# A change to a kernel

A Trainium2 kernel in raw Bass. Each change is traced through the code before it is run; then its result is given, and at the end why.

## The inputs

From the reference program:

~~~python
kernel_name = 'mk_xattn_ffn_d2_seqx_r4_08d087'
~~~

The reference program's inputs, by name, type and shape:

~~~text
x: float32 [8, 112, 256]
ctx_512: float32 [8, 375, 128]
L0_xattn_Wq: float32 [256, 256]
L0_xattn_bq: float32 [256]
L0_xattn_Wk: float32 [128, 256]
L0_xattn_bk: float32 [256]
L0_xattn_Wv: float32 [128, 256]
L0_xattn_bv: float32 [256]
L0_ffn_gate_W: float32 [8, 256]
L0_ffn_W_gate: float32 [8, 1024, 256]
L0_ffn_W_up: float32 [8, 1024, 256]
L0_ffn_W_down: float32 [8, 256, 1024]
L1_xattn_Wq: float32 [256, 256]
L1_xattn_bq: float32 [256]
L1_xattn_Wk: float32 [128, 256]
L1_xattn_bk: float32 [256]
L1_xattn_Wv: float32 [128, 256]
L1_xattn_bv: float32 [256]
L1_xattn_Wo: float32 [256, 256]
L1_xattn_bo: float32 [256]
L1_ffn_w1: float32 [8, 1024, 256]
L1_ffn_w2: float32 [8, 256, 512]
L1_ffn_router_w: float32 [8, 256]
~~~

## The kernel

This version passes the check below. Parts that the changes do not touch are left out, as marked.

~~~python
from contextlib import ExitStack
import concourse.bass as bass
from concourse import mybir
ALU = mybir.AluOpType
ACT = mybir.ActivationFunctionType
F32 = mybir.dt.float32
F16 = mybir.dt.float16
I32 = mybir.dt.int32
U32 = mybir.dt.uint32
AX = mybir.AxisListType
ds = bass.ds
B, T, D = 8, 112, 256
KEYS, C = 375, 128
KC, NKC = 125, 3
KD = D // 128
E = 8
TOPK = 2
HEADS, DK = 16, 16
HP = 4
NTOK = B * T
SLOTS = 128
TILES = (NTOK * TOPK + E * (SLOTS - 1)) // SLOTS
CPE = NTOK // SLOTS
FC = 256
PHASES = (1024 // FC, 512 // FC)
EW = KD * 2 * FC + (FC // 128) * D
WSCALE = 256.0
EPS = 1e-5
NB = 4
SINK_ITERS, SINK_EPS = 20, 0.05
SINK_SEGS = 3
SINK_TURNS = (SINK_ITERS - 2) // SINK_SEGS
assert SINK_SEGS * SINK_TURNS + 2 == SINK_ITERS
class Chain:
    def __init__(self, eng, sem):
        self.eng, self.sem, self.base, self.n = eng, sem, 0, 0
    def __call__(self, ins):
        self.n += 1
        ins.then_inc(self.sem, 1)
        self.eng.wait_ge(self.sem, self.base + self.n)
    def enter(self, i, per, start):
        self.base, self.n = start + i * per, 0
    def leave(self, per, trips, start):
        assert self.n == per, (self.n, per)
        self.base, self.n = start + trips * per, 0
    @property
    def now(self):
        return self.base + self.n
class Step:
    def __init__(self, i, k):
        self.i, self.k = i, k
    def __add__(self, n):
        return self.i * 4 + (self.k + n)
    @property
    def at(self):
        return self + 0
class Batch:
    def __init__(self, i, k):
        self.i, self.k = i, k
    def __add__(self, n):
        return Batch(self.i, self.k + n)
def count(b, per, n):
    if isinstance(b, Batch):
        assert b.k * per + n >= 0
        return b.i * (2 * per) + (b.k * per + n)
    return b * per + n
def parity(b):
    return (b.k if isinstance(b, Batch) else b) % 2
TAIL = {0: "rcT", 3: "wo", 12: "xnT2", 14: "logits"}
NEXT = {1: "v0", 5: "xnT1", 6: "v1", 7: "q", 8: "k0", 9: "k1", 10: "k2", 11: "k3"}
BOTH = {**TAIL, **NEXT}
def unit_count(b, kind, name):
    order = [kind[h] for h in sorted(kind)]
    if isinstance(b, Batch) or b in range(1, B):
        first = count(b, len(BOTH), 2 * len(NEXT) - len(BOTH))
    else:
        first = {-1: 0, 0: len(NEXT), B: B * len(BOTH) - len(TAIL)}[b]
    return first + order.index(name)
def norm_count(b, second):
    if second:
        return count(b, 2, 2 * B + 4) if isinstance(b, Batch) or b < B - 2 else 2 * B + b + B + 1
    return count(b, 2, 2 * B - 1) if isinstance(b, Batch) or b > 1 else 2 * B + b + 1
def unit_bank(kind, name):
    return 6 + [kind[h] for h in sorted(kind)].index(name) % 2
def slot3(h):
    return 1 if h == HEADS - 1 else h % 3
def before3(h):
    return {0: -4, 1: -1, 2: -2, HEADS - 1: HEADS - 3}.get(h, h - 3)
def build(nc, a):
    ctx = ExitStack()
    with ctx:
        def sb(name, shape, dt=F32):
            return ctx.enter_context(nc.sbuf_tensor(name, shape, dt))
        sems = {}
        def S(name):
            if name not in sems:
                sems[name] = ctx.enter_context(nc.semaphore(name))
            return sems[name]
        pb = [ctx.enter_context(nc.psum_tensor(f"bank{i}", [128, 512], F32)) for i in range(8)]
        pall = None
        xg_dram = nc.dram_tensor("expert_rows", [TILES * SLOTS, D], F32, kind="Internal").ap()
        ys_dram = nc.dram_tensor("expert_results", [TILES * SLOTS, D], F32, kind="Internal").ap()
# ... lines 103 to 113 left out
        bq0 = sb("bq0", [128, KD])
        bk0 = sb("bk0", [128, KD])
        bv0 = sb("bv0", [T, D])
        fold = sb("fold", [128, 2 * C + 4])
        wq1 = sb("wq1", [128, KD, HP * 128])
        wk1 = sb("wk1", [C, HP * 128])
        wv1 = sb("wv1", [C, D])
        wo1 = sb("wo1", [128, HP, D])
        bq1 = sb("bq1", [128, HP])
        bq1s = sb("bq1s", [128, HP])
        bk1 = sb("bk1", [128, HP])
        lowrow = sb("lowrow", [128, 1])
        bv1 = sb("bv1", [128, HP])
        bo1 = sb("bo1", [T, D])
        router = sb("router", [128, 2, KD, E])
# ... lines 129 to 174 left out
        REGION = 10752
        region = sb("region", [128, REGION])
        XT = TILES * KD * 128
# ... lines 178 to 182 left out
        def carve(p, *dims):
            n = 1
            for v in dims:
                n *= v
            v = region[0:p, at[0]:at[0] + n]
            at[0] += n
            assert at[0] <= REGION, at
            if len(dims) == 1:
                return v
            names = "abcd"[:len(dims)]
            return v.rearrange(f"p ({' '.join(names)}) -> p {' '.join(names)}",
                               **{k: d for k, d in zip(names[1:], dims[1:])})
        def carve16(p, *dims):
            n = 1
            for v in dims:
                n *= v
            v = carve(p, (n + 1) // 2).bitcast(F16)[:, 0:n]
            names = "abcd"[:len(dims)]
            return v.rearrange(f"p ({' '.join(names)}) -> p {' '.join(names)}",
                               **{k: d for k, d in zip(names[1:], dims[1:])})
        NP = 4
        probs = carve(T, NP, KEYS)
        both = at[0]
# ... lines 206 to 210 left out
        upd0 = carve(T, NB, D)
        wq0T = carve(128, KD, D)
        wk0T = carve(128, KD, C)
        wv0 = carve(C, D)
        at[0] = both
        kst = carve16(128, 2 * HP, KEYS)
# ... lines 217 to 220 left out
        qlo = carve16(128, 2 * HP, T)
        v1h = carve16(KC, 2 * NKC, HEADS, 2, DK)
        eThi = carve16(KC, 3, NKC * T)
        eTlo = carve16(KC, 3, NKC * T)
        rce = carve(T, HEADS * 2 * DK)
        rcT = carve(128, HP * T)
        catT = carve(128, HP * T)
        nb1 = carve(T, HEADS)
        rs1 = carve(T, 2, HEADS)
        rc1 = carve(T, HEADS)
        def bc(ap, shape):
            return ap.to_broadcast(shape) if hasattr(ap, "to_broadcast") else ap.broadcast(shape)
        block = ctx.enter_context(nc.Block())
        NPH = sum(PHASES)
        def w_src(c0):
            return a["wst"][:, c0]
        def rows_in(eng, lay):
            eng.wait_ge(S("scattered"), 16 * TOPK * B * (lay + 1))
            n = TILES // 3
            for part in range(3):
                eng.dma_start(yacc[:, part * n:(part + 1) * n, :],
                              xg_dram.rearrange("(s p) d -> p s d", p=SLOTS)[:, part * n:(part + 1) * n, :]
                              ).then_inc(S(f"rows_in{part}"), 16)
        def results(eng, lay):
            eng.wait_ge(S("y_acc"), TILES * sum(PHASES[:lay + 1]))
            eng.dma_start(ys_dram.rearrange("(s p) d -> p s d", p=SLOTS), yacc).then_inc(S("ys_out"), 16)
        @block.sync
        def _(sp):
            sp.dma_start(x[:], a["x"].rearrange("b t d -> t b d")).then_inc(S("x_in"), 16)
            for dst, src in ((wq0T, "wq0T"), (wk0T, "wk0T"), (wv0, "wv0"), (bq0, "bq0"), (bk0, "bk0"),
                             (bv0, "bv0"), (wq1, "wq1"), (wk1, "wk1"), (wv1, "wv1"), (wo1, "wo1"),
                             (bq1, "bq1"), (bk1, "bk1"), (bv1, "bv1"), (bo1, "bo1"), (router, "router"), (lowrow, "lowrow")):
                sp.dma_start(dst[:], a[src]).then_inc(S("weights_in"), 16)
            def ctx_in(i, u, wait):
                if wait is not None:
                    sp.wait_ge(S("k_sb"), wait * HP)
                sp.dma_start(ctT[:, u, :], a["ctxT"][:, ds(i * 2 + u, 1), :].rearrange("p o k -> p (o k)")
                             ).then_inc(S(f"ctx_in{u}"), 16)
            def ctx0_in(b):
                if b >= NB:
                    sp.wait_ge(S("z_ps"), b - NB + 1)
                sp.dma_start(ct0[:, b % NB, :], a["ctxT"][:, b, :]).then_inc(S(f"ctx0_in{b % NB}"), 16)
                sp.dma_start(ctN[:, b % NB, :, :], a["ctxN"][:, b, :, :]).then_inc(S(f"ctx0_in{b % NB}"), 16)
            def chunk_in(c, v, wait):
                if wait is not None:
                    sp.wait_ge(S("w_hi"), wait * 2)
                    sp.wait_ge(S("w_lo"), wait * 2)
                sp.dma_start(stage[:, v, :], a["wst"][:, ds(c, 1), :].rearrange("p o n -> p (o n)")
                             ).then_inc(S(f"w_in{v}"), 16)
            for b in range(NB):
                ctx0_in(b)
            for c in range(E // 2):
                chunk_in(c, c % 2, c - 1 if c >= 2 else None)
            for b in range(NB, B):
                ctx0_in(b)
            for c in range(E // 2, E):
                chunk_in(c, c % 2, c - 1)
            for u in range(2):
                ctx_in(0, u, None)
            rows_in(sp, 0)
            with sp.Fori(E // 2, (PHASES[0] + 1) * E // 2) as i:
                for v in range(2):
                    chunk_in(i * 2 + v, v, i * 2 + v - 1)
            results(sp, 0)
            with sp.Fori(1, 4) as i:
                for u in range(2):
                    ctx_in(i, u, i * 2 - 1 + u)
            rows_in(sp, 1)
            with sp.Fori((PHASES[0] + 1) * E // 2, NPH * E // 2) as i:
                for v in range(2):
                    chunk_in(i * 2 + v, v, i * 2 + v - 1)
            results(sp, 1)
            for b in range(0, B, 2):
                sp.wait_ge(S("x_done"), b + 2)
                sp.dma_start(a["out"][b:b + 2].rearrange("b t d -> t b d"), x[:, b:b + 2, :]
                             ).then_inc(S("out_done"), 16)
            sp.wait_ge(S("out_done"), 16 * B // 2)
        @block.gpsimd
        def _(pool):
# ... lines 300 to 322 left out
            def root(n, u):
                pool.wait_ge(S("var_ready"), n)
                pool.tensor_tensor(rstd[:, u, :], vare[:, u, :], mhalf[:], ALU.pow
                                   ).then_inc(S("rstd_ready"), 1)
            def widen(n):
                pool.wait_ge(S("rc_ready"), n)
                pool.tensor_tensor(rce[:].rearrange("p (h d) -> p h d", h=HEADS),
                                   rc1[:].unsqueeze(2).to_broadcast([T, HEADS, 2 * DK]),
                                   ones[0:T, 0:2 * DK].unsqueeze(1).to_broadcast([T, HEADS, 2 * DK]),
                                   ALU.mult).then_inc(S("rc_wide"), 1)
            def gather(b):
                for k in range(TOPK):
                    pool.indirect_dma_start(
                        out=yg[:, k, b, :], out_offset=None, in_=ys_dram,
                        in_offset=bass.IndirectOffsetOnAxis(ap=slot[:, k, b:b + 1], axis=0),
                    ).then_inc(S(f"gathered{b}"), 16)
            def q_halves(b):
                u = parity(b)
                pool.wait_ge(S("q_in"), count(b, 1, 1))
                pool.tensor_tensor(qhi[:, u * HP:(u + 1) * HP, :], qf[:], ones[:, 0:1].unsqueeze(2).to_broadcast(
                    [128, HP, T]), ALU.mult).then_inc(S("q_hi"), 1)
                pool.wait_ge(S("q_hi"), count(b, 1, 1))
                pool.tensor_tensor(qlo[:, u * HP:(u + 1) * HP, :], qf[:], qhi[:, u * HP:(u + 1) * HP, :],
                                   ALU.subtract).then_inc(S("q_sb"), 1)
            def k_halves(b, m):
                pool.wait_ge(S("k_in"), count(b, HP, m + 1))
                if isinstance(b, Batch) or b or m:
                    pool.wait_ge(S("k_sb"), count(b, HP, m))
                pool.tensor_tensor(kmh[:], kf[:, m, :], lowrow[:].to_broadcast([128, KEYS]), ALU.mult
                                   ).then_inc(S("k_hi"), 1)
                pool.wait_ge(S("k_hi"), count(b, HP, m + 1))
                pool.tensor_tensor(kst[:, parity(b) * HP + m, :], kf[:, m, :], kmh[:], ALU.subtract
                                   ).then_inc(S("k_sb"), 1)
            for lay in range(2):
# ... lines 357 to 388 left out
                for k in range(TOPK):
                    for b in range(B):
                        pool.indirect_dma_start(
                            out=xg_dram, out_offset=bass.IndirectOffsetOnAxis(ap=slot[:, k, b:b + 1], axis=0),
                            in_=xn[:, b, :], in_offset=None).then_inc(S("scattered"), 16)
                pool.wait_ge(S("ys_out"), 16 * (lay + 1))
                if lay == 1:
                    for b in range(B):
                        gather(b)
        def pipeline(A, Bf, Cf, extra=None, eng=None):
            def step(s, par):
                A(s, par, None)
                Bf(Step(s.i, s.k - 1) if isinstance(s, Step) else s - 1, 1 - par)
                Cf(Step(s.i, s.k - 2) if isinstance(s, Step) else s - 2, par)
            A(0, 0, 0)
            A(1, 1, 1)
            Bf(0, 0)
            for s in (2, 3):
                step(s, s % 2)
            with eng.Fori(0, 4) as i:
                for q in range(4):
                    step(Step(i, 4 + q), q % 2)
                    if extra is not None:
                        extra(i, q // 2, q % 2)
            step(TILES - 1, 0)
            last = TILES - 1
            Bf(last, last % 2)
            Cf(last - 1, (last - 1) % 2)
            Cf(last, last % 2)
        @block.tensor
        def _(pe):
            pe.wait_ge(S("weights_in"), 16 * 16)
            pe.wait_ge(S("const"), 7)
            pe.wait_ge(S("pool_step"), 4)
            f = pb[7]
            for k in range(KD):
                for e in range(KD):
                    pe.matmul(f[:, k * C:(k + 1) * C], wq0T[:, e, k * 128:(k + 1) * 128], wk0T[:, e, :],
                              start=(e == 0), stop=(e == KD - 1))
            for e in range(KD):
                pe.matmul(f[:, 2 * C:2 * C + 1], wk0T[:, e, :], bq0[:, e:e + 1], start=(e == 0), stop=(e == 1))
            for k in range(KD):
                for e in range(KD):
                    pe.matmul(f[:, 2 * C + 1 + k:2 * C + 2 + k], wq0T[:, e, k * 128:(k + 1) * 128],
                              bk0[:, e:e + 1], start=(e == 0), stop=(e == 1))
            for e in range(KD):
                last = pe.matmul(f[:, 2 * C + 3:2 * C + 4], bq0[:, e:e + 1].to_broadcast([128, 128]),
                                 bk0[:, e:e + 1], start=(e == 0), stop=(e == 1))
            for m in range(HP):
                last = pe.matmul(pb[6][0:T, 0:D], bv1[:, m:m + 1].to_broadcast([128, T]), wo1[:, m, :],
                                 start=(m == 0), stop=(m == HP - 1))
            last.then_inc(S("fold_ps"), 1)
            pe.wait_ge(S("fold_sb"), 1)
            def turn(lay, i, half):
                for u in range(NB):
                    n = i * (2 * NB) + (half * NB + u + 1)
                    pe.wait_ge(S("ln_ready"), n)
                    for k in range(KD):
                        last = pe.transpose(pb[u][:, k * T:(k + 1) * T], xnb[:, u, k * 128:(k + 1) * 128],
                                            ident[0:T, 0:T])
                    last.then_inc(S("xnT_ps"), 1)
            def route(lay, i):
                for u in range(NB):
                    pe.wait_ge(S("xnT_sb"), i * (2 * NB) + (NB + u + 1))
                    for k in range(KD):
                        last = pe.matmul(pb[u][0:T, 256:256 + E], xnT[:, u, k, :], router[:, lay, k, :],
                                         start=(k == 0), stop=(k == 1))
                    last.then_inc(S("logit_ps"), 1)
            with pe.Fori(0, B // NB) as i:
# ... lines 458 to 489 left out
                for u in range(NB):
                    n = i * NB + (u + 1)
                    pe.wait_ge(S("z_sb"), n)
                    pe.matmul(pb[u][0:T, 0:D], zT[:, u, :], wv0[:], start=True, stop=True
                              ).then_inc(S("o_ps"), 1)
                turn(0, i, 1)
                route(0, i)
            def routing(lay):
                if lay == 0:
                    pe.wait_ge(S("cmax_part"), 1)
                    pe.transpose(pb[0][0:E, 0:T], cc[:], ident[0:T, 0:T]).then_inc(S("cmaxT"), 1)
                    pe.wait_ge(S("cdiag_ready"), 1)
                    pe.matmul(pb[1][0:T, 0:E], ones[0:E, 0:T], cdiag[:], start=True, stop=True
                              ).then_inc(S("cmax_all"), 1)
                    def colsum(n):
                        pe.wait_ge(S("colpart"), n)
                        pe.matmul(pb[0][0:T, 0:E], ones[0:T, 0:T], cl[:], start=True, stop=True
                                  ).then_inc(S("colsum"), 1)
                    colsum(1)
                    colsum(2)
                    with pe.Fori(0, SINK_SEGS) as j:
                        for k in range(SINK_TURNS):
                            colsum(j * SINK_TURNS + (3 + k))
                pe.wait_ge(S("mask_ready"), lay + 1)
                rank = pb[2][0:T, 0:B * E]
                pe.matmul(rank, lower16[:], m1h[:].rearrange("p b e -> p (b e)"), start=True, stop=False)
                for b in range(B - 1):
                    later = B - 1 - b
                    pe.matmul(pb[2][0:T, (b + 1) * E:B * E].rearrange("p (b e) -> p b e", e=E), ones16[:],
                              msk[:, b:b + 1, :].to_broadcast([T, later, E]), start=False, stop=False)
                pe.matmul(rank, lower16[:], m2h[:].rearrange("p b e -> p (b e)"), start=False, stop=True)
                for b in range(B):
                    last = pe.matmul(pb[3][0:T, 0:E], ones16[:], msk[:, b, :], start=(b == 0),
                                     stop=(b == B - 1))
                last.then_inc(S("rank_ps"), 1)
            def experts(lay):
                for s in range(TILES):
                    g0 = lay * TILES + s
                    pe.wait_ge(S(f"rows_in{s // (TILES // 3)}"), 16 * (lay + 1))
                    if s >= 8:
                        pe.wait_ge(S("xT_sb"), g0 - 7)
                    for k in range(KD):
                        last = pe.transpose(pb[s % 8][:, k * 128:(k + 1) * 128],
                                            yacc[:, s, k * 128:(k + 1) * 128], ident[:])
                    last.then_inc(S("rows_turned"), 1)
                pe.wait_ge(S("xT_sb"), TILES * (lay + 1))
                pe.wait_ge(S("te_ready"), lay + 1)
                regs = [pe.alloc_register(f"expert_at{lay}{q}") for q in range(4)]
                def expert_at(s):
                    return regs[(s.k if isinstance(s, Step) else s) % 4]
                for p in range(PHASES[lay]):
                    ph = sum(PHASES[:lay]) + p
                    G = ph * TILES
                    w = ph % 2
                    pe.wait_ge(S("w_lo"), (ph + 1) * E * 2)
                    pe.wait_ge(S("w_hi"), (ph + 1) * E * 2)
                    def gate_up(s, par, first):
                        pe.reg_load(expert_at(s), te[0:1, ds(s + 0, 1)])
                        off = pe.snap(expert_at(s), min_val=0, max_val=(E - 1) * EW)
                        if first is None:
                            pe.wait_ge(S("h_ready"), s + (G - 1))
                        elif G:
# ... lines 552 to 559 left out
                    def st_at(st, s, k):
                        if isinstance(s, int):
                            return st[:, s, k, :]
                        return st[:, ds(s.at, 1), k, :].rearrange("p o n -> p (o n)")
                    def turn_h(s, par):
                        pe.wait_ge(S("h_ready"), s + (G + 1))
                        if G or not isinstance(s, int) or s >= 2:
                            pe.wait_ge(S("hT_lo"), s + (G - 1))
                        for k in range(FC // 128):
                            last = pe.transpose(pb[2 + par][:, k * 128:(k + 1) * 128],
                                                hh[:, par, k * 128:(k + 1) * 128], ident[:])
                        last.then_inc(S("hT_ps"), 1)
                    def down(s, par):
                        off = pe.snap(expert_at(s), min_val=0, max_val=(E - 1) * EW)
                        pe.wait_ge(S("hT_lo"), s + (G + 1))
                        if G or not isinstance(s, int) or s >= 2:
                            pe.wait_ge(S("y_acc"), s + (G - 1))
                        n = 0
                        for k in range(FC // 128):
                            for st, mvg in ((hThi, whi), (hThi, wlo), (hTlo, whi)):
                                last = pe.matmul(pb[4 + par][:, 0:D], st[:, par, k, :],
                                                 mvg[:, w, ds(off + KD * 2 * FC + k * D, D)],
                                                 start=(n == 0), stop=(n == 3 * (FC // 128) - 1))
                                n += 1
                        last.then_inc(S("y_ps"), 1)
                    pipeline(gate_up, turn_h, down, eng=pe)
            routing(0)
            experts(0)
            def taken(name, of):
                if name in ("xnT1", "xnT2"):
                    pe.wait_ge(S("xnT_sb"), norm_count(of, int(name == "xnT2")))
                elif name == "q":
                    pe.wait_ge(S("q_in"), count(of, 1, 1))
                elif name in ("v0", "v1"):
                    pe.wait_ge(S("v_sb"), count(of, 2, 1 + int(name == "v1")))
                elif name[0] == "k":
                    pe.wait_ge(S("k_in"), count(of, HP, int(name[1]) + 1))
                elif name == "rcT":
                    pe.wait_ge(S("rcT_sb"), count(of, 1, 1))
                elif name == "wo":
                    pe.wait_ge(S("wo_used"), count(of, 1, 1))
                else:
                    pe.wait_ge(S("la_ready"), count(of, 1, B + 1))
            def unit(b, kind, name, of):
# ... lines 604 to 619 left out
                elif name == "q":
                    pe.wait_ge(S("xnT_sb"), norm_count(of, 0))
                    for m in range(HP):
                        for k in range(KD):
                            last = pe.matmul(w[:, m * T:(m + 1) * T], wq1[:, k, m * 128:(m + 1) * 128],
                                             xnT[:, 0, k, :], start=(k == 0), stop=(k == 1))
                elif name in ("v0", "v1"):
# ... lines 627 to 665 left out
            def turn_p(b, h):
                pe.wait_ge(S("e_ready"), count(b, HEADS, h + 1))
                if isinstance(b, Batch) or b > 0 or h >= 2:
                    pe.wait_ge(S("eT_lo"), count(b, HEADS, h - 1))
                for j in range(NKC):
                    last = pe.transpose(pb[3 + h % 2][0:KC, j * T:(j + 1) * T],
                                        probs[:, h % NP, j * KC:(j + 1) * KC], ident[0:T, 0:T])
                last.then_inc(S("eT_ps"), 1)
            def values(b, h):
# ... lines 675 to 687 left out
                last.then_inc(S("av_ps"), 1)
            def heads(b, kind, first=False, final=False):
                for h in range(HEADS):
                    if h + 2 < HEADS:
# ... lines 692 to 718 left out
        def _(act):
            def xnT_out(lay, i, half):
                for u in range(NB):
                    n = i * (2 * NB) + (half * NB + u + 1)
                    act.wait_ge(S("xnT_ps"), n)
                    nc.scalar.copy(xnT[:, u, :, :].rearrange("p k t -> p (k t)"), pb[u][:, 0:KD * T]
                                   ).then_inc(S("xnT_sb"), 1)
                    if half:
                        nc.scalar.copy(xn[:, ds(i * NB + u, 1), :].rearrange("p o d -> p (o d)"), xnb[:, u, :]
                                       ).then_inc(S("xn_kept"), 1)
            def w_hi(c, v, m, half):
                act.wait_ge(S(f"w_in{v}"), m * 16 + 16)
                nc.scalar.mul(whi[:, c[0], ds(c[1] * EW + half * (EW // 2), EW // 2)],
                              stage[:, v, half * (EW // 2):(half + 1) * (EW // 2)], WSCALE
                              ).then_inc(S("w_hi"), 1)
            with act.Fori(0, B // NB) as i:
                def chunk_hi(c):
                    for half in range(2):
                        w_hi((0, i * (E // 2) + c), c % 2, i * 2 + c // 2, half)
# ... lines 738 to 754 left out
            def routing(lay):
                lv = la[:].rearrange("p b e -> p (b e)")
                pv = pi[:].rearrange("p b e -> p (b e)")
                n = S("act_in")
                if lay == 1:
                    act.wait_ge(n, 5 + 2 * 3 + 1)
                    nc.scalar.activation(pv, lv, ACT.Exp).then_inc(S("act_out"), 1)
                    return
                act.wait_ge(n, 1)
                nc.scalar.activation(pv, lv, ACT.Exp).then_inc(S("act_out"), 1)
                act.wait_ge(n, 2)
                nc.scalar.activation(rl[:], rr[:], ACT.Ln).then_inc(S("act_out"), 1)
                act.wait_ge(n, 3)
                nc.scalar.activation(pv, lv, ACT.Exp).then_inc(S("act_out"), 1)
                act.wait_ge(n, 4)
                nc.scalar.activation(cc[:], pb[0][0:T, 0:E], ACT.Ln).then_inc(S("act_out"), 1)
                act.wait_ge(n, 5)
                nc.scalar.activation(pv, lv, ACT.Exp).then_inc(S("act_out"), 1)
                with act.Fori(0, SINK_SEGS) as i:
                    act.wait_ge(n, i * 2 + 6)
                    nc.scalar.activation(rl[:], rr[:], ACT.Ln).then_inc(S("act_out"), 1)
                    nc.scalar.activation(tmp[:, 0, :], cc[:], ACT.Ln).then_inc(S("act_out"), 1)
                    act.wait_ge(n, i * 2 + 7)
                    nc.scalar.activation(pv, lv, ACT.Exp).then_inc(S("act_out"), 1)
            def experts(lay):
                for s in range(TILES):
                    g0 = lay * TILES + s
                    act.wait_ge(S("rows_turned"), g0 + 1)
                    nc.scalar.copy(xThi[:, s, :, :].rearrange("p k n -> p (k n)"), pb[s % 8][:, 0:KD * 128]
                                   ).then_inc(S("xT_hi"), 1)
                for p in range(PHASES[lay]):
                    ph = sum(PHASES[:lay]) + p
                    G = ph * TILES
                    def silu(s, par, first):
                        act.wait_ge(S("gu_ps"), s + (G + 1))
                        if first is None:
                            act.wait_ge(S("h_ready"), s + (G - 1))
                        elif G:
                            act.wait_ge(S("h_ready"), G)
                        nc.scalar.activation(sg[:, par, :], pb[par][:, 0:FC], ACT.Silu, scale=1.0 / WSCALE
                                             ).then_inc(S("silu_ready"), 1)
                    def hT_high(s, par):
                        act.wait_ge(S("hT_ps"), s + (G + 1))
                        if G or not isinstance(s, int) or s >= 2:
                            act.wait_ge(S("y_ps"), s + (G - 1))
                        nc.scalar.copy(hThi[:, par, :, :].rearrange("p k n -> p (k n)"), pb[2 + par][:, 0:FC]
                                       ).then_inc(S("hT_hi"), 1)
                    def split(i, v, half):
                        w_hi(((ph + 1) % 2, i * 2 + v), v, i + (ph + 1) * (E // 2), half)
                    pipeline(silu, hT_high, lambda s, par: None, split if ph + 1 < NPH else None, act)
# ... lines 805 to 833 left out
            def xn_of(b):
                if isinstance(b, Batch):
                    return xn[:, ds(b.i * 2 + b.k, 1), :].rearrange("p o d -> p (o d)")
                return xn[:, b, :]
            def exponent(b, h):
                act.wait_ge(S("nb1_ready"), count(b, HEADS, h + 1))
                nc.scalar.activation(probs[:, h % NP, :], pb[slot3(h)][0:T, 0:KEYS], ACT.Exp,
                                     bias=nb1[:, h:h + 1], accum_out=rs1[:, parity(b), h:h + 1]
                                     ).then_inc(S("e_ready"), 1)
            def eT_high(b, h):
                act.wait_ge(S("eT_ps"), count(b, HEADS, h + 1))
                if isinstance(b, Batch) or b > 0 or h >= 3:
                    act.wait_ge(S("av_ps"), count(b, HEADS, before3(h) + 1))
                nc.scalar.copy(eThi[:, slot3(h), :], pb[3 + h % 2][0:KC, 0:NKC * T]).then_inc(S("eT_hi"), 1)
            def heads(b, kind, first=False, final=False):
                for h in range(HEADS):
                    if h + 1 < HEADS:
                        exponent(b, h + 1)
                    elif not final:
                        exponent(b + 1, 0)
                    if h - 1 in kind:
                        unit(b, kind, kind[h - 1], b + 1 if kind[h - 1] in NEXT.values() else b + -1)
                    eT_high(b, h)
            for name in NEXT.values():
                unit(-1, NEXT, name, 0)
            exponent(0, 0)
            heads(0, NEXT, first=True)
            with act.Fori(0, (B - 2) // 2) as i:
                heads(Batch(i, 1), BOTH)
                heads(Batch(i, 2), BOTH)
            heads(B - 1, TAIL, final=True)
            for name in TAIL.values():
                unit(B, TAIL, name, B - 1)
            routing(1)
            experts(1)
        @block.vector
        def _(dve):
            ch = Chain(dve, S("dve_step"))
            dve.wait_ge(S("fold_ps"), 1)
            nc.vector.tensor_copy(fold[:], pb[7][:, 0:2 * C + 4]).then_inc(S("fold_sb"), 1)
            dve.wait_ge(S("fold_sb"), 1)
            dve.wait_ge(S("x_in"), 16)
            dve.wait_ge(S("weights_in"), 16 * 16)
            dve.wait_ge(S("const"), 7)
            dve.wait_ge(S("pool_step"), 5)
            ch(nc.vector.tensor_copy(lower16[:], lower[:]))
            ch(nc.vector.tensor_copy(ones16[:], ones[0:T, 0:T]))
            def carry(u):
                nc.vector.memset(carrier[:, u, :], 0.0)
            ch(nc.vector.scalar_tensor_tensor(bo1[:], pb[6][0:T, 0:D], 0.5, bo1[:], ALU.mult, ALU.add))
            ch(nc.vector.tensor_scalar(bq1s[:], bq1[:], DK ** -0.5, None, ALU.mult))
            def xb(i, u):
                return x[:, ds(i * NB + u, 1), :].rearrange("p o d -> p (o d)")
            def norm(lay, i, half):
                for u in range(NB):
                    n = i * (2 * NB) + (half * NB + u + 1)
                    carry(2 * u)
                    ch(nc.vector.bn_stats(stats[:, u, :], xb(i, u)))
                    carry(2 * u + 1)
                    ch(nc.vector.bn_aggr(mv[:, u, :], stats[:, u, :]))
                    nc.vector.tensor_scalar(vare[:, u, :], mv[:, u, 1:2], EPS, None, ALU.add
                                            ).then_inc(S("var_ready"), 1)
                for u in range(NB):
                    n = i * (2 * NB) + (half * NB + u + 1)
                    dve.wait_ge(S("rstd_ready"), n)
                    if half == 0:
                        kept = i * NB + 1
                        dve.wait_ge(S("xn_kept"), kept)
                    nc.vector.tensor_scalar(xnb[:, u, :], xb(i, u), mv[:, u, 0:1], rstd[:, u, :],
                                            ALU.subtract, ALU.mult).then_inc(S("ln_ready"), 1)
            def logits(lay, i):
                for u in range(NB):
                    dve.wait_ge(S("logit_ps"), i * NB + (u + 1))
                    nc.vector.tensor_scalar(la[:, ds(i * NB + u, 1), :].rearrange("p o e -> p (o e)"),
                                            pb[u][0:T, 256:256 + E], -1.0 / SINK_EPS if lay == 0 else 1.0,
                                            None, ALU.mult).then_inc(S("la_ready"), 1)
            def w_lo(w, e, chunk, v, m, half):
                at = ds(e * EW + half * (EW // 2), EW // 2)
                dve.wait_ge(S(f"w_in{v}"), m * 16 + 16)
                dve.wait_ge(S("w_hi"), chunk * 2 + (1 + half))
                nc.vector.scalar_tensor_tensor(wlo[:, w, at], stage[:, v, half * (EW // 2):(half + 1) * (EW // 2)],
                                               WSCALE, whi[:, w, at], ALU.mult, ALU.subtract
                                               ).then_inc(S("w_lo"), 1)
            per = NB * (2 * 2 + 2 + 2)
            start = ch.now
            with dve.Fori(0, B // NB) as i:
                def chunk_lo(c):
                    for half in range(2):
                        w_lo(0, i * (E // 2) + c, i * (E // 2) + c, c % 2, i * 2 + c // 2, half)
                ch.enter(i, per, start)
                norm(0, i, 0)
                for u in range(NB):
                    n = i * NB + (u + 1)
                    dve.wait_ge(S("a_ps"), n)
                    nc.vector.tensor_scalar(qbk[:, u, :], pb[u][0:T, 400:401], fold[0:T, 2 * C + 3:2 * C + 4],
                                            None, ALU.add).then_inc(S("qbk_ready"), 1)
                for u in range(NB):
                    n = i * NB + (u + 1)
# ... lines 932 to 944 left out
                for u in range(NB):
# ... lines 946 to 948 left out
                    ch(nc.vector.scalar_tensor_tensor(upd0[:, u, :], pb[u][0:T, 0:D], rc0[:, u, :], bv0[:],
                                                      ALU.mult, ALU.add))
                    nc.vector.tensor_tensor(xb(i, u), xb(i, u), upd0[:, u, :], ALU.add).then_inc(S("x_upd"), 1)
                dve.wait_ge(S("x_upd"), i * NB + NB)
                norm(0, i, 1)
# ... lines 954 to 957 left out
            def v3(t):
                return t[:]
            def over_e(t):
                return t[:].unsqueeze(2).to_broadcast([T, B, E])
            def over_b(t):
                return t.unsqueeze(1).to_broadcast([T, B, E])
            def routing(lay):
                a_in, a_out = S("act_in"), S("act_out")
                if lay == 0:
                    ch(nc.vector.tensor_reduce(rr[:], la[:], AX.X, ALU.max))
                    nc.vector.tensor_tensor(la[:], la[:], over_e(rr), ALU.subtract).then_inc(a_in, 1)
                    dve.wait_ge(a_out, 1)
                    nc.vector.tensor_reduce(rr[:], pi[:], AX.X, ALU.add).then_inc(a_in, 1)
                    dve.wait_ge(a_out, 2)
                    ch(nc.vector.tensor_tensor(la[:], la[:], over_e(rl), ALU.subtract))
# ... lines 973 to 989 left out
                    def sink_turn(n):
                        ch(nc.vector.tensor_tensor(tmp[:], pi[:], over_b(cc[:]), ALU.mult))
                        ch(nc.vector.tensor_reduce(rl[:], tmp[:], AX.X, ALU.add))
                        ch(nc.vector.reciprocal(rr[:], rl[:]))
                        ch(nc.vector.tensor_tensor(tmp[:], pi[:], over_e(rr), ALU.mult))
                        nc.vector.tensor_reduce(cl[:], tmp[:].rearrange("p b e -> p e b"), AX.X, ALU.add
                                                ).then_inc(S("colpart"), 1)
                        dve.wait_ge(S("colsum"), n)
                        ch(nc.vector.reciprocal(cc[:], pb[0][0:T, 0:E]))
# ... lines 999 to 1001 left out
                    with dve.Fori(0, SINK_SEGS) as j:
# ... lines 1003 to 1007 left out
                        ch(nc.vector.tensor_tensor(la[:], la[:], over_e(rl), ALU.add))
                        nc.vector.tensor_tensor(la[:], la[:], over_b(tmp[:, 0, :]), ALU.add).then_inc(a_in, 1)
                        dve.wait_ge(a_out, j * 3 + 8)
                        ch(nc.vector.memset(cc[:], 1.0))
# ... lines 1012 to 1022 left out
                for k, hot in enumerate((m1h, m2h)):
# ... lines 1024 to 1030 left out
                    if k == 0:
                        ch(nc.vector.scalar_tensor_tensor(pi[:], hot[:], -2.0, pi[:], ALU.mult, ALU.add))
                nc.vector.tensor_tensor(msk[:], m1h[:], m2h[:], ALU.add).then_inc(S("mask_ready"), 1)
                dve.wait_ge(S("rank_ps"), lay + 1)
                ch(nc.vector.tensor_copy(cl[:], pb[3][0:T, 0:E]))
# ... lines 1036 to 1056 left out
            def experts(lay):
                for s in range(TILES):
                    g0 = lay * TILES + s
                    dve.wait_ge(S("xT_hi"), g0 + 1)
                    nc.vector.tensor_tensor(xTlo[:, s, :, :].rearrange("p k n -> p (k n)"),
                                            pb[s % 8][:, 0:KD * 128],
                                            xThi[:, s, :, :].rearrange("p k n -> p (k n)"), ALU.subtract
                                            ).then_inc(S("xT_sb"), 1)
                for p in range(PHASES[lay]):
                    ph = sum(PHASES[:lay]) + p
                    G = ph * TILES
                    def product(s, par, first):
                        dve.wait_ge(S("silu_ready"), s + (G + 1))
                        if first is None:
                            dve.wait_ge(S("hT_ps"), s + (G - 1))
                        elif G:
                            dve.wait_ge(S("hT_ps"), G)
                        nc.vector.scalar_tensor_tensor(hh[:, par, :], pb[par][:, FC:2 * FC], 1.0 / WSCALE,
                                                       sg[:, par, :], ALU.mult, ALU.mult
                                                       ).then_inc(S("h_ready"), 1)
                    def hT_low(s, par):
                        dve.wait_ge(S("hT_hi"), s + (G + 1))
                        nc.vector.tensor_tensor(hTlo[:, par, :, :].rearrange("p k n -> p (k n)"),
                                                pb[2 + par][:, 0:FC],
                                                hThi[:, par, :, :].rearrange("p k n -> p (k n)"), ALU.subtract
                                                ).then_inc(S("hT_lo"), 1)
                    def add(s, par):
                        dve.wait_ge(S("y_ps"), s + (G + 1))
                        to = yacc[:, s, :] if isinstance(s, int) else yacc[:, ds(s.at, 1), :].rearrange("p o d -> p (o d)")
                        if p == 0:
                            ins = nc.vector.tensor_scalar(to, pb[4 + par][:, 0:D], 1.0 / WSCALE, None, ALU.mult)
                        else:
                            ins = nc.vector.scalar_tensor_tensor(to, pb[4 + par][:, 0:D], 1.0 / WSCALE, to,
                                                                 ALU.mult, ALU.add)
                        ins.then_inc(S("y_acc"), 1)
                    def split(i, v, half):
                        w_lo((ph + 1) % 2, i * 2 + v, i * 2 + (v + (ph + 1) * E), v, i + (ph + 1) * (E // 2), half)
                    pipeline(product, hT_low, add, split if ph + 1 < NPH else None, dve)
            def combine(lay, b):
                dve.wait_ge(S(f"gathered{b}"), 16 * TOPK * (lay + 1))
                ch(nc.vector.scalar_tensor_tensor(x[:, b, :], yg[:, 0, b, :], wtop[:, lay, 0, b:b + 1],
                                                  x[:, b, :], ALU.mult, ALU.add))
                ins = nc.vector.scalar_tensor_tensor(x[:, b, :], yg[:, 1, b, :], wtop[:, lay, 1, b:b + 1],
                                                     x[:, b, :], ALU.mult, ALU.add)
                if lay == 0:
                    ch(ins)
                else:
                    ins.then_inc(S("x_done"), 1)
            routing(0)
            experts(0)
            combine(0, 0)
            def x_of(b):
                if isinstance(b, Batch):
                    return x[:, ds(b.i * 2 + b.k, 1), :].rearrange("p o d -> p (o d)")
                return x[:, b, :]
            def spread(b, u, part):
                if part == 0:
                    carry(2 * u)
                    nc.vector.bn_stats(stats[:, u, :], x_of(b)).then_inc(S("stats_ready"), 1)
                elif part == 1:
                    dve.wait_ge(S("stats_ready"), norm_count(b, u) + (-2 * B))
                    carry(2 * u + 1)
                    nc.vector.bn_aggr(mv[:, u, :], stats[:, u, :]).then_inc(S("mean_ready"), 1)
                else:
                    dve.wait_ge(S("mean_ready"), norm_count(b, u) + (-2 * B))
                    nc.vector.tensor_scalar(vare[:, u, :], mv[:, u, 1:2], EPS, None, ALU.add
                                            ).then_inc(S("var_ready"), 1)
            def normal(b, second):
                dve.wait_ge(S("rstd_ready"), norm_count(b, second))
                nc.vector.tensor_scalar(xnb[:, second, :], x_of(b), mv[:, second, 0:1], rstd[:, second, :],
                                        ALU.subtract, ALU.mult).then_inc(S("ln_ready"), 1)
            def unit(b, kind, name, of):
                n = unit_count(b, kind, name)
# ... lines 1130 to 1132 left out
                if name == "q":
                    dve.wait_ge(S("unit_ps"), n + 1)
                    nc.vector.scalar_tensor_tensor(
                        qf[:], w[:, 0:HP * T].rearrange("p (m t) -> p m t", t=T), DK ** -0.5,
                        bq1s[:].unsqueeze(2).to_broadcast([128, HP, T]), ALU.mult, ALU.add
                        ).then_inc(S("q_in"), 1)
                elif name in ("v0", "v1"):
# ... lines 1140 to 1150 left out
                elif name == "wo":
                    dve.wait_ge(S("unit_ps"), n + 1)
                    nc.vector.tensor_tensor(upd[:, 0, :], w[0:T, 0:D], bo1[:], ALU.add).then_inc(S("wo_used"), 1)
                    dve.wait_ge(S("wo_used"), count(of, 1, 1))
                    ch(nc.vector.tensor_tensor(x_of(of), x_of(of), upd[:, 0, :], ALU.add))
# ... lines 1156 to 1160 left out
            def maximum(b, h):
                dve.wait_ge(S("ss_ps"), count(b, HEADS, h + 1))
                nc.vector.tensor_reduce(nb1[:, h:h + 1], pb[slot3(h)][0:T, 0:KEYS], AX.X, ALU.max,
                                        negate=True).then_inc(S("nb1_ready"), 1)
            def eT_low(b, h):
                dve.wait_ge(S("eT_hi"), count(b, HEADS, h + 1))
                nc.vector.tensor_tensor(eTlo[:, slot3(h), :], pb[3 + h % 2][0:KC, 0:NKC * T],
                                        eThi[:, slot3(h), :], ALU.subtract).then_inc(S("eT_lo"), 1)
            def over_sums(b):
                dve.wait_ge(S("e_ready"), count(b, HEADS, HEADS))
                nc.vector.reciprocal(rc1[:], rs1[:, parity(b), :]).then_inc(S("rc_ready"), 1)
            def heads(b, kind, first=False, final=False):
                for h in range(HEADS):
                    name = kind.get(h - 1)
# ... lines 1175 to 1224 left out
_SHAPES = {}
def kernel(**inputs):
# ... lines 1227 to 1230 left out
    def chunks(w, k):
        return w.reshape(k, 128, -1).transpose(1, 0, 2)
    def pad_heads(w):
        r = w.reshape(w.shape[0], HEADS, DK)
        return np.concatenate([r, r], axis=2).reshape(w.shape[0], 2 * HEADS * DK)
# ... lines 1236 to 1272 left out
    for name, v in arr.items():
        v = np.ascontiguousarray(v)
        arrays[f"in_{name}"] = v
        aps[name] = nc.dram_tensor(f"in_{name}", v.shape, mybir.dt.from_np(v.dtype), kind="ExternalInput").ap()
    aps["out"] = nc.dram_tensor("out_x", (B, T, D), F32, kind="ExternalOutput").ap()
# ... lines 1278 to 1281 left out
~~~

## The check

Each version is built for the chip and then run in the instruction-level simulator with its race detector on. The run must end, and the outputs must be finite and agree with the reference within bounds. A version can fail by a data race, a semaphore race, a deadlock, NaN or inf, wrong values, a read of memory that it has not written, or a refusal by the build. The simulator fills memory that was never written with NaN and refuses most reads of bytes that still belong to an earlier tile.

## Change 1, to the kernel above

~~~diff
--- before.py
+++ after.py
@@ -26,6 +26,7 @@
 EW = KD * 2 * FC + (FC // 128) * D
 WSCALE = 256.0
 EPS = 1e-5
+ROW_PARTS = 7
 NB = 4
 SINK_ITERS, SINK_EPS = 20, 0.05
 SINK_SEGS = 3
@@ -236,8 +237,8 @@
             return a["wst"][:, c0]
         def rows_in(eng, lay):
             eng.wait_ge(S("scattered"), 16 * TOPK * B * (lay + 1))
-            n = TILES // 3
-            for part in range(3):
+            n = TILES // ROW_PARTS
+            for part in range(ROW_PARTS):
                 eng.dma_start(yacc[:, part * n:(part + 1) * n, :],
                               xg_dram.rearrange("(s p) d -> p s d", p=SLOTS)[:, part * n:(part + 1) * n, :]
                               ).then_inc(S(f"rows_in{part}"), 16)
@@ -247,10 +248,12 @@
         @block.sync
         def _(sp):
             sp.dma_start(x[:], a["x"].rearrange("b t d -> t b d")).then_inc(S("x_in"), 16)
-            for dst, src in ((wq0T, "wq0T"), (wk0T, "wk0T"), (wv0, "wv0"), (bq0, "bq0"), (bk0, "bk0"),
-                             (bv0, "bv0"), (wq1, "wq1"), (wk1, "wk1"), (wv1, "wv1"), (wo1, "wo1"),
-                             (bq1, "bq1"), (bk1, "bk1"), (bv1, "bv1"), (bo1, "bo1"), (router, "router"), (lowrow, "lowrow")):
-                sp.dma_start(dst[:], a[src]).then_inc(S("weights_in"), 16)
+            first = ((wq0T, "wq0T"), (wk0T, "wk0T"), (bq0, "bq0"), (bk0, "bk0"), (wv0, "wv0"), (bv0, "bv0"),
+                     (router, "router"))
+            later = ((wq1, "wq1"), (wk1, "wk1"), (wv1, "wv1"), (wo1, "wo1"), (bq1, "bq1"), (bk1, "bk1"),
+                     (bv1, "bv1"), (bo1, "bo1"), (lowrow, "lowrow"))
+            for dst, src in first:
+                sp.dma_start(dst[:], a[src]).then_inc(S("attn0_in"), 16)
             def ctx_in(i, u, wait):
                 if wait is not None:
                     sp.wait_ge(S("k_sb"), wait * HP)
@@ -269,6 +272,8 @@
                              ).then_inc(S(f"w_in{v}"), 16)
             for b in range(NB):
                 ctx0_in(b)
+            for dst, src in later:
+                sp.dma_start(dst[:], a[src]).then_inc(S("attn1_in"), 16)
             for c in range(E // 2):
                 chunk_in(c, c % 2, c - 1 if c >= 2 else None)
             for b in range(NB, B):
@@ -417,7 +422,7 @@
             Cf(last, last % 2)
         @block.tensor
         def _(pe):
-            pe.wait_ge(S("weights_in"), 16 * 16)
+            pe.wait_ge(S("attn0_in"), 16 * 7)
             pe.wait_ge(S("const"), 7)
             pe.wait_ge(S("pool_step"), 4)
             f = pb[7]
@@ -434,9 +439,6 @@
             for e in range(KD):
                 last = pe.matmul(f[:, 2 * C + 3:2 * C + 4], bq0[:, e:e + 1].to_broadcast([128, 128]),
                                  bk0[:, e:e + 1], start=(e == 0), stop=(e == 1))
-            for m in range(HP):
-                last = pe.matmul(pb[6][0:T, 0:D], bv1[:, m:m + 1].to_broadcast([128, T]), wo1[:, m, :],
-                                 start=(m == 0), stop=(m == HP - 1))
             last.then_inc(S("fold_ps"), 1)
             pe.wait_ge(S("fold_sb"), 1)
             def turn(lay, i, half):
@@ -525,7 +527,7 @@
             def experts(lay):
                 for s in range(TILES):
                     g0 = lay * TILES + s
-                    pe.wait_ge(S(f"rows_in{s // (TILES // 3)}"), 16 * (lay + 1))
+                    pe.wait_ge(S(f"rows_in{s // (TILES // ROW_PARTS)}"), 16 * (lay + 1))
                     if s >= 8:
                         pe.wait_ge(S("xT_sb"), g0 - 7)
                     for k in range(KD):
@@ -583,6 +585,11 @@
                                 n += 1
                         last.then_inc(S("y_ps"), 1)
                     pipeline(gate_up, turn_h, down, eng=pe)
+            pe.wait_ge(S("attn1_in"), 16 * 9)
+            for m in range(HP):
+                last = pe.matmul(pb[6][0:T, 0:D], bv1[:, m:m + 1].to_broadcast([128, T]), wo1[:, m, :],
+                                 start=(m == 0), stop=(m == HP - 1))
+            last.then_inc(S("bv_ps"), 1)
             routing(0)
             experts(0)
             def taken(name, of):
@@ -873,15 +880,13 @@
             nc.vector.tensor_copy(fold[:], pb[7][:, 0:2 * C + 4]).then_inc(S("fold_sb"), 1)
             dve.wait_ge(S("fold_sb"), 1)
             dve.wait_ge(S("x_in"), 16)
-            dve.wait_ge(S("weights_in"), 16 * 16)
+            dve.wait_ge(S("attn0_in"), 16 * 7)
             dve.wait_ge(S("const"), 7)
             dve.wait_ge(S("pool_step"), 5)
             ch(nc.vector.tensor_copy(lower16[:], lower[:]))
             ch(nc.vector.tensor_copy(ones16[:], ones[0:T, 0:T]))
             def carry(u):
                 nc.vector.memset(carrier[:, u, :], 0.0)
-            ch(nc.vector.scalar_tensor_tensor(bo1[:], pb[6][0:T, 0:D], 0.5, bo1[:], ALU.mult, ALU.add))
-            ch(nc.vector.tensor_scalar(bq1s[:], bq1[:], DK ** -0.5, None, ALU.mult))
             def xb(i, u):
                 return x[:, ds(i * NB + u, 1), :].rearrange("p o d -> p (o d)")
             def norm(lay, i, half):
@@ -1103,6 +1108,9 @@
                 else:
                     ins.then_inc(S("x_done"), 1)
             routing(0)
+            dve.wait_ge(S("bv_ps"), 1)
+            ch(nc.vector.scalar_tensor_tensor(bo1[:], pb[6][0:T, 0:D], 0.5, bo1[:], ALU.mult, ALU.add))
+            ch(nc.vector.tensor_scalar(bq1s[:], bq1[:], DK ** -0.5, None, ALU.mult))
             experts(0)
             combine(0, 0)
             def x_of(b):
~~~

### Trace

1. The hunks, in the diff's order.
 - `ROW_PARTS = 7` is a new constant.
 - `rows_in` cuts `yacc`/`xg_dram` into 7 parts, on semaphores `rows_in0..6`.
 - The sync queue's weight list splits into `first` on `attn0_in` and `later` on `attn1_in`; `later` is issued after four `ctx0_in` calls.
 - PE's start waits on `attn0_in`, 16*7.
 - The `bv1`/`wo1` matmul into `pb[6]` leaves the prologue.
 - PE `experts` indexes `rows_in` by `TILES // ROW_PARTS`.
 - The `bv1` matmul now stands before PE's `routing(0)`, behind `attn1_in` 16*9, and increments `bv_ps`.
 - DVE's start waits on `attn0_in`; the `bo1` and `bq1s` instructions leave it.
 - Those two instructions return between DVE's `routing(0)` and `experts(0)`, behind `bv_ps`.

2. Row parts. NTOK = 896, so TILES = (1792 + 1016)//128 = 2808//128 = 21. Then n = 21//7 = 3. Part 0 covers tiles 0..2, part 3 covers 9..11, part 6 covers 18..20, so all 21 are covered. PE indexes `s // 3`: s=0 gives 0, s=10 gives 3, s=20 gives 6. Each semaphore gets 16 per layer and PE waits for `16 * (lay + 1)`. Can layer 1's increment meet layer 0's wait? Layer 1's `rows_in` waits for `scattered` at 512, and the sync queue has already waited in `results(sp, 0)` for `y_acc`, which follows layer 0's transposes. The counts agree. The change adds four part semaphores, two weight semaphores and `bv_ps`, and drops `weights_in`: six more net. The printed names do not come near the 256 that the Trainium skill's overview page gives.

3. Weight counts. The old list has 16 entries, matching 16*16. `first` holds wq0T, wk0T, bq0, bk0, wv0, bv0, router: 7. `later` holds wq1, wk1, wv1, wo1, bq1, bk1, bv1, bo1, lowrow: 9. The union is the old 16, none lost, and each wait is for the full total of its semaphore, so no partial completion can satisfy it.

4. Can anything read a `later` tensor before it lands? PE reads `wq1`, `wk1`, `wv1`, `wo1`, `bv1` after `pe.wait_ge(S("attn1_in"), 16 * 9)`. DVE reads `bo1` and `bq1` after `bv_ps`, which a matmul behind that wait increments. Pool reads `lowrow` in `k_halves` after `k_in`, which belongs to the layer 1 units, and these need PE's unit matmuls issued after the same wait. `bk1` is used in left-out unit lines; the printed order puts units after `experts(0)`. These close on the `attn1_in` wait.

5. The `first` tensors: the fold matmuls read wq0T, wk0T, bq0, bk0; `wv0`, `bv0` and `router` are read later by PE and DVE, both past 16*7. `fold_ps` now rides on the last matmul into `pb[7]`. PE matmuls complete in program order, so it still covers all fold writes.

6. Could the new waits block? The sync queue issues `later` after `ctx0_in(0..3)`, which have no wait because b < NB. So `attn1_in` reaches 144 without help from PE. PE increments `bv_ps` before `routing(0)`, and DVE asks for it only after its own `routing(0)`. DVE's routing needs PE's `colsum`, `cmaxT` and `rank_ps`, all of which PE can issue without DVE's later instruction. No cycle appears.

7. Chain counts. Two `ch` calls move from before the loop to after `routing(0)`. The loop's `start = ch.now` is taken dynamically, and `ch.base` moves with it. The printed waits on `dve_step` are made by the chain itself. This closes.

8. Operands of the new placement. The `bo1` instruction has one PSUM input, `pb[6][0:T, 0:D]`, and an SBUF output; 256 fp32 columns fit one bank. The matmul starts with `start=(m == 0)`, so its group clears its own bits. Earlier layer 0 use of `pb[6]` lies in left-out lines (458 to 489) and stays undecided.

9. The new lifetime of `pb[6]`. Before the change, DVE read it in its prologue, before its first `ln_ready`, which PE waits for. Now the read is `ch(nc.vector.scalar_tensor_tensor(bo1[:], pb[6][0:T, 0:D], ...))` after `routing(0)`. Who writes `pb[6]` next? PE `experts(0)` has `pe.transpose(pb[s % 8][:, k * 128:(k + 1) * 128], yacc[:, s, ...], ident[:])`; s=6 gives bank 6, columns 0..255, the same bytes.
 Which waits stand before s=6? PE `routing(0)` ends with a wait on `mask_ready` 1, which DVE increments inside its routing, before the `bo1` read. Then `rows_in0` for s=0..2, `rows_in1` for 3..5, `rows_in2` for 6. `if s >= 8: pe.wait_ge(S("xT_sb"), g0 - 7)` does not apply at s=6; the first such wait is at s=8.

10. Does `rows_in2` carry an order from the DVE read? It follows `scattered` 16*2*8 = 256, posted by Pool's scatters, which need `slot` from DVE's routing. Some of the routing tail and Pool's waits are left out (1036 to 1056, 357 to 388). Yet the read comes after the whole of `routing(0)`, so any semaphore posted inside routing precedes it. After the read, DVE posts only its own `dve_step` for `bo1` and `bq1s`, then waits for `xT_hi`, which needs PE's transposes. The only waiter printed for `dve_step` is DVE. A Pool wait on an `experts` product would deadlock, so it cannot be the missing edge.
 The `bo1` read and the s=6 transpose therefore have no path between them. The scatter and load latency usually leaves time, but that is duration, not a wait. The PSUM page of the Trainium skill calls for a semaphore guard by bank and quadrant, and says a TensorE write and a VectorE read there collide with no stall.

11. The tile at s=14 also uses bank 6, but it waits for `xT_sb` 7, which DVE posts after the `bo1` read. Layer 1's experts are far later. The unguarded pair is s=6 of layer 0 only.

12. Weighing. The row split, weight counts and new waits hold. The moved `pb[6]` read is left unordered against PE's s=6 transpose, and a race detector based on semaphore order should flag it even if timing keeps the values right. No deadlock, refusal or unwritten read precedes it in the printed lines. The forecast is a data race on PSUM bank 6; the remaining doubt is an unseen Pool wait or a detector that goes by time.

Verdict before the run: it fails with a data race (chance of passing: 13 in 100).

### Result

The version failed with a data race.

~~~text
PsumBankConflict: PSUM bank conflict (core 0): PE WRITE(bank6) and the earlier DVE READ(bank6) both use PSUM bank 6, partitions 0-31, and nothing orders them: the earlier instruction is DVE instruction #359 and engine PE is only synchronized with DVE instructions through #358.
Prior Instruction I-8461 : DVE TensorScalarPtr wait:S[bv_ps]>=1 out=[dt.float32@bo1_set:[[256, 112], [1, 256]]] in=[dt.float32@bank6_set:[[512, 112], [1, 256]], 0.5, dt.float32@bo1_set:[[256, 112], [1, 256]]] op0=AluOpType.mult reverse0=False op1=AluOpType.add reverse1=False apply_transpose=False is_tensor_scalar_addr=False is_scalar_tensor_tensor=True is_tensor_tensor_scan=False negate_second_output=False  update:S[dve_step]++1
Current Instruction I-913 :  PE Matmult wait:S[rows_in2]>=16 out=[dt.float32@bank6_set:[[512, 128], [1, 128]]] in=[dt.float32@ident_set:[[128, 128], [1, 128]], dt.float32@region_set+6912:[[10752, 128], [1, 128]]] start_tensor_calc=True stop_tensor_calc=True is_transpose=True tile_size=(128, 128) tile_position=(0, 0) 
~~~

## Trying a fix

Steps 9 and 10 found this: DVE #359 is the `bo1` read behind `bv_ps` >= 1, and the PE write behind `rows_in2` >= 16 is the s=6 transpose. Placing the read ahead of DVE's `routing(0)` lets the existing `mask_ready` wait order it.

~~~diff
--- before.py
+++ after.py
@@ -1108,8 +1108,8 @@
                 else:
                     ins.then_inc(S("x_done"), 1)
-            routing(0)
             dve.wait_ge(S("bv_ps"), 1)
             ch(nc.vector.scalar_tensor_tensor(bo1[:], pb[6][0:T, 0:D], 0.5, bo1[:], ALU.mult, ALU.add))
             ch(nc.vector.tensor_scalar(bq1s[:], bq1[:], DK ** -0.5, None, ALU.mult))
+            routing(0)
             experts(0)
             combine(0, 0)
~~~

The chain wait now completes the `bo1` read before DVE posts `colpart` or `mask_ready`, and PE waits for both before its transposes. PE issues the `bv_ps` matmul before `routing(0)`, so no cycle arises. The two chain steps now precede the sinkhorn loop, whose start count lies in left-out lines and is likely taken from `ch.now`. That, and a fault hidden later, are the remaining risks. Chance of passing: 91 in 100.

The patched version passed the check.

The patched version passed, which agrees with the printed order: `mask_ready`, posted after the read, orders it before the s=6 transpose. It was not run on a chip. This cures the fault. It gives up an overlap: DVE's `routing(0)` now starts only after `bv_ps`, so behind `attn1_in`. The forecast's remark on the loop's start count is a guess at left-out lines, marked as likely. The row split and weight split stay, neither tested alone.

## Why change 1 failed

The deciding rule is on the Trainium skill's PSUM page: guard by bank and quadrant, since a TensorE write meeting a VectorE read there collides without a stall. In the passing kernel the read stood in the prologue, ahead of every `ln_ready` that PE waits for. The read could return wrong data whenever the two overlap, or when the read comes late; that is not run.

The trace in hindsight. The forecast was right. Steps 9 and 10 decided it and hold: they named the read, the transpose and the missing edge. Step 10 rested partly on left-out Pool and routing lines; the message's "only synchronized with DVE instructions through #358" settles that doubt. Step 8 left earlier use of `pb[6]` undecided and step 4 rested on left-out lines for `bk1`; the patched version's pass shows that the simulator objects to neither, with the same weight split and row parts. Step 11 names the PE write as the only unguarded access. ScalarE's s=6 copy out of `pb[6]`, behind `rows_turned`, had no order against the DVE read either, and the patch orders it through the same `mask_ready` wait. The run reported no second fault.

To carry over. When a PSUM read is moved later on its engine, find the next accesses to that bank and quadrant by the other engines, and check that each waits, directly or through other engines, for an increment that shows the read complete (on the read itself, on a later compute instruction of its engine, or behind a wait or drain that covers it), not for one posted before it.
